# A change to a kernel

A Trainium2 kernel in raw Bass. Each change is traced through the code before it is run; then its result is given, and at the end why.

## The inputs

From the reference program:

~~~python
kernel_name = 'mk_conv_attn_hybrid_d2_conv_nhwc128_r4_824e5c'
~~~

The reference program's inputs, by name, type and shape:

~~~text
x: float32 [16, 16, 16, 32]
L0_conv_w_qkv: float32 [32, 384]
L0_conv_w_out: float32 [128, 32]
L0_conv_b_out: float32 [32]
L0_conv_g_ln: float32 [32]
L0_conv_b_ln: float32 [32]
L1_attn_Wq: float32 [32, 32]
L1_attn_Wk: float32 [32, 32]
L1_attn_Wv: float32 [32, 32]
L1_ffn_W: float32 [32, 32]
L1_ffn_V: float32 [32, 32]
L1_ffn_gamma: float32 [32]
L1_ffn_beta: float32 [32]
~~~

## The kernel

This version passes the check below. Parts that the changes do not touch are left out, as marked.

~~~python
from contextlib import ExitStack
import numpy as np
import concourse.bass as bass
from concourse import mybir
ALU = mybir.AluOpType
ACT = mybir.ActivationFunctionType
F32 = mybir.dt.float32
BF16 = mybir.dt.bfloat16
I32 = mybir.dt.int32
AX_X = mybir.AxisListType.X
P = 128
def conv_attn_rnn(nc, x, w_qkv, w_out, b_out, g_ln, b_ln, w_q, w_k, w_v, w_ffn, v_ffn, gamma, beta, out):
    B, HH, WW, C = x.shape
    T = HH * WW
    G = P // C
    R = B // G
    HALVES = T // P
    HEADS = w_out.shape[0] // C
    TW = HALVES * P
    RC = G * HALVES * C
    ATTN_SCALE = float(C) ** -0.5
    MASKED = -1e30
    EPS = 1e-5
    assert (P, G, R, HALVES, HEADS) == (128, 4, 4, 2, 4)
    STRIDE = 4
    CHUNKS = T // STRIDE
    WARM = 12
    LEAD = WARM // STRIDE
    STEPS = WARM + STRIDE
    CHAINS = 2
    RPC = R // CHAINS
    AGREE = 2.0 ** -20
    with ExitStack() as ctx:
        def sb(name, shape, dt=F32):
            return ctx.enter_context(nc.sbuf_tensor(name, shape, dt))
        def sem(name):
            return ctx.enter_context(nc.semaphore(name))
        bank = [ctx.enter_context(nc.psum_tensor(f"bank{i}", [P, 512], F32)) for i in range(8)]
        x_tok = sb("x_tok", [P, R, HALVES, G, C])
        wqkv4 = sb("wqkv4", [P, 3 * P])
# ... lines 41 to 58 left out
        vT_bd = sb("vT_bd", [P, P])
        score_bd = sb("score_bd", [P, P])
        ident = sb("ident", [P, P])
        ident_b = sb("ident_b", [P, P], BF16)
        rep_id = sb("rep_id", [C, G, C])
        negid_b = sb("negid_b", [P, P], BF16)
# ... lines 65 to 77 left out
        xnT = sb("xnT", [P, R, TW])
# ... lines 79 to 81 left out
        qmax_b = sb("qmax_b", [P, R, HALVES, G, HEADS], BF16)
        kmax_b = sb("kmax_b", [P, R, G], BF16)
        qshift = sb("qshift", [P, R, P], BF16)
        kshift = sb("kshift", [P, R, P], BF16)
# ... lines 86 to 90 left out
        z4 = sb("z4", [P, R, G * HALVES, HEADS * C])
# ... lines 92 to 102 left out
        tnT_b = sb("tnT_b", [P, R, TW], BF16)
        uT = sb("uT", [P, R, TW])
        uT_b = sb("uT_b", [P, R, TW], BF16)
        v1 = sb("v1", [P, R, HALVES, G, C + 1])
        smax_b = sb("smax_b", [P, R, HALVES, G], BF16)
        sshift = sb("sshift", [P, R, P], BF16)
        probsT = eqk[:, :, :, 0:3 * P]
        psum_r = sb("psum_r", [P, R, G * HALVES])
        attn = sb("attn", [P, R, G * HALVES, C])
        t2 = sb("t2", [P, R, G * HALVES, C])
        tn2T = sb("tn2T", [P, R, TW])
# ... lines 114 to 119 left out
        wxn = sb("wxn", [P, STRIDE, R, CHUNKS])
        ys = sb("ys", [P, R, CHUNKS, STRIDE])
        warm = sb("warm", [P, WARM, R, CHUNKS])
# ... lines 123 to 126 left out
        state = sb("state", [P, R, STRIDE])
# ... lines 128 to 135 left out
        s_rows = sem("s_rows")
# ... lines 137 to 153 left out
        s_negA = sem("s_negA")
        s_shA = sem("s_shA")
        s_qk = sem("s_qk")
        s_expA = sem("s_expA")
        s_gram = sem("s_gram")
        s_gramS = sem("s_gramS")
# ... lines 160 to 162 left out
        s_z4 = sem("s_z4")
# ... lines 164 to 171 left out
        s_tnT = sem("s_tnT")
# ... lines 173 to 181 left out
        s_st = sem("s_st")
        s_expB = sem("s_expB")
        s_pv = sem("s_pv")
        s_attn = sem("s_attn")
        s_T2 = sem("s_T2")
        s_tn2T = sem("s_tn2T")
        s_wx = sem("s_wx")
# ... lines 189 to 192 left out
        s_bnrs = sem("s_bnrs")
        s_wxn = sem("s_wxn")
        s_zero = sem("s_zero")
        s_pre = [sem(f"s_pre{c}") for c in range(CHAINS)]
        s_y = [sem(f"s_y{c}") for c in range(CHAINS)]
        s_yT = sem("s_yT")
        s_fin = sem("s_fin")
        s_stored = sem("s_stored")
# ... lines 201 to 204 left out
        s_state = sem("s_state")
        s_kept = sem("s_kept")
        def batches(dram, r, h):
            rows = dram.rearrange("(g r) (h q) w c -> r h (q w) g c", g=G, h=HALVES)
            return rows[r, h]
        def step_by_step(engine):
            engine.wait_ge(s_flag, 1)
            return engine.If(engine.value_load(again[0:1, 0:1], min_val=0, max_val=P) > 0)
        block = ctx.enter_context(nc.Block())
        @block.sync
        def _(sp):
            for r in range(R):
                for h in range(HALVES):
                    sp.dma_start(x_tok[:, r, h], batches(x, r, h)).then_inc(s_x[r], 16)
            sp.dma_start(wout_sb[:], w_out).then_inc(s_wout, 16)
            sp.dma_start(brow[C:C + 1, :], b_out.rearrange("(a c) -> a c", a=1)).then_inc(s_wout, 16)
            def store(time):
                for r in range(R):
                    sp.wait_ge(s_fin, time * R + r + 1)
                    for h in range(HALVES):
                        sp.dma_start(batches(out, r, h), out_tok[:, r, h]).then_inc(s_stored, 16)
            store(0)
            with step_by_step(sp):
                store(1)
                sp.wait_ge(s_stored, 2 * 16 * R * HALVES)
            sp.wait_ge(s_stored, 16 * R * HALVES)
# ... lines 231 to 233 left out
            def link(ins):
                count[0] += 1
                ins.then_inc(s_pool, 1)
                pool.wait_ge(s_pool, count[0])
            def select(t, op, fill, base, pattern, mult=1):
                return pool.affine_select(out=t, in_=t, compare_op=op, fill=fill, base=base,
                                          pattern=pattern, channel_multiplier=mult)
# ... lines 241 to 248 left out
            def gn(r):
                pool.wait_ge(s_gnve, r + 1)
                pool.tensor_tensor(gn_rs[:, r:r + 1], gn_ve[:, r:r + 1], halfneg[:, 0:1], ALU.pow).then_inc(s_gnrs, 1)
# ... lines 252 to 281 left out
            def heads(r):
                pool.wait_ge(s_z4, G * (r + 1))
                link(pool.tensor_tensor(z4[:, r, :, 0:2 * C], z4[:, r, :, 0:2 * C], z4[:, r, :, 2 * C:4 * C], ALU.add))
                pool.tensor_tensor(z[:, r], z4[:, r, :, 0:C], z4[:, r, :, C:2 * C], ALU.add).then_inc(s_z, 1)
                pool.wait_ge(s_z, r + 1)
                pool.tensor_tensor(zg[:, r], z[:, r], gln_bc[:, None, :].broadcast_to([P, 8, C]),
                                   ALU.mult).then_inc(s_zg, 1)
# ... lines 289 to 322 left out
        def _(act):
# ... lines 324 to 331 left out
            def evac(dst, src, ready, n, done):
                act.wait_ge(ready, n)
                act.copy(dst, src).then_inc(done, 1)
# ... lines 335 to 339 left out
            def exp_a(r):
                for g in range(G):
                    act.wait_ge(s_qk, r * G + g + 1)
                    act.activation(eqk[:, r, g], bank[g][:], ACT.Exp).then_inc(s_expA, 1)
# ... lines 344 to 346 left out
            def square_z(r):
                act.wait_ge(s_z, r + 1)
                act.activation(sq[:, 0, r], z[:, r], ACT.Square).then_inc(s_sq[0], 1)
            def gram_out(r):
                evac(gram[:, r], bank[4][0:C + 1, :], s_gram, r + 1, s_gramS)
            def project(r):
                evac(tnT[:, r], bank[5][:, 0:TW], s_T, r + 1, s_tnT)
                evac(uT[:, r], bank[6][:, 0:TW], s_u, r + 1, s_uT)
                evac(v1[:, r, :, :, 0:C], bank[6][:, 256:512].rearrange("p (h g c) -> p h g c", h=2, g=G),
                     s_u, r + 1, s_v1)
            def exp_b(r):
                for g in range(G):
                    act.wait_ge(s_st, r * G + g + 1)
                    act.activation(probsT[:, r, g], bank[g][:, 0:3 * P], ACT.Exp).then_inc(s_expB, 1)
            def finish(r):
                evac(tn2T[:, r], bank[4][:, 0:TW], s_T2, r + 1, s_tn2T)
                evac(wxT[:, r], bank[4][:, 0:TW], s_wx, r + 1, s_wxS)
            def square_1(r):
                square(1, tc[:, 0], r)
            def square_2(r):
                square(2, tc[:, 1], r)
            exp_a(0)
            gram_out(0)
            for r in range(1, R):
                exp_a(r)
                square_z(r - 1)
                if r == R - 1:
                    project(0)
                    project(1)
                gram_out(r)
                if r < R - 1:
                    square_1(r - 1)
            square_z(3)
            square_1(2)
            exp_b(0)
            project(2)
            square_1(3)
            exp_b(1)
            square_2(0)
            project(3)
            exp_b(2)
            square_2(1)
            finish(0)
            exp_b(3)
            square_2(2)
            finish(1)
            square_2(3)
            finish(2)
            finish(3)
            for s in range(STEPS):
                j0 = max(0, LEAD - s // STRIDE)
                for c in range(CHAINS):
                    rr = slice(c * RPC, (c + 1) * RPC)
                    dst = warm[:, s, rr, j0:] if s < WARM else ys[:, rr, :, s - WARM]
                    if s == 0:
                        act.wait_ge(s_wxn, 1)
                        src = wxn[:, 0, rr, 0:CHUNKS - j0]
                    else:
                        act.wait_ge(s_pre[c], s)
                        src = bank[2 * c + s % 2][:, 0:RPC * CHUNKS].rearrange("p (r j) -> p r j", r=RPC)[:, :, j0:]
                    if s == 0 and c == 0:
                        act.wait_ge(s_rows, 2)
                    act.activation(dst, src, ACT.Sigmoid).then_inc(s_y[c], 1)
            with step_by_step(act):
                with act.Fori(0, CHUNKS) as j:
                    act.wait_ge(s_kept, j + 1)
                    for m in range(STRIDE):
                        act.wait_ge(s_mm, j * STRIDE + (m + 1))
                        act.activation(state[:, :, m], bank[m][:, 0:R], ACT.Sigmoid).then_inc(s_state, 1)
        @block.vector
        def _(dve):
            count = [0]
            def link(ins):
                count[0] += 1
                ins.then_inc(s_dve, 1)
                dve.wait_ge(s_dve, count[0])
# ... lines 423 to 451 left out
            def weights():
# ... lines 453 to 476 left out
                dve.tensor_copy(wvT_bd[:], bank[2][:, P:2 * P])
                dve.tensor_copy(wT_bd[:], bank[2][:, 2 * P:3 * P])
                dve.tensor_copy(vT_bd[:], bank[2][:, 3 * P:4 * P]).then_inc(s_wev, 1)
                dve.memset(v1[:, :, :, :, C:], 1.0)
                dve.memset(warm[:, :, :, 0:LEAD], 0.0).then_inc(s_rows, 1)
            def max_a(r):
                for g in range(G):
                    dve.wait_ge(s_maxA, r * G + g + 1)
                    dve.tensor_reduce(qmax_b[:, r, :, g, :],
                                      bank[g][:, 0:256].rearrange("p (h e d) -> p h e d", h=2, d=C), AX_X, ALU.max)
                    dve.tensor_reduce(kmax_b[:, r, g:g + 1], bank[g][:, 256:512], AX_X, ALU.max).then_inc(s_redA, 1)
            def shift_a(r):
                dve.wait_ge(s_negA, r + 1)
                dve.tensor_copy(qshift[0:32, r], bank[7][0:32, 0:P])
                dve.tensor_copy(kshift[0:G, r], bank[7][0:G, P:2 * P]).then_inc(s_shA, 1)
            def contexts(r):
                m = [bank[5 + half][:, 0:272].rearrange("p (g n) -> p g n", g=2) for half in range(2)]
                for half in range(2):
                    dve.wait_ge(s_ctx, 2 * r + half + 1)
                    ins = dve.reciprocal(ksum_r[:, r, 2 * half:2 * half + 2], m[half][:, :, P])
                link(ins)
                for g in range(G):
                    ins = dve.scalar_tensor_tensor(
                        out=ctxo[:, r, g, 0:P], in0=m[g // 2][:, g % 2, 0:P], scalar=ksum_r[:, r, g:g + 1],
                        in1=blockmask[:].rearrange("p h c -> p (h c)"), op0=ALU.mult, op1=ALU.mult)
                    if g % 2:
                        ins.then_inc(s_ctxS, 1)
            def heads(r):
                for g in range(G):
                    dve.wait_ge(s_out, r * G + g + 1)
                    o = bank[(7, 4)[g % 2]][:, 0:264].rearrange("p (h n) -> p h n", h=2)
                    rq = qsum_r[:, r, g].rearrange("p (h e) -> p h e", h=2)
                    link(dve.reciprocal(rq, o[:, :, P:P + HEADS]))
                    dve.tensor_tensor(z4[:, r].rearrange("p (h g) (e c) -> p g h e c", h=2, e=HEADS)[:, g],
                                      o[:, :, 0:P].rearrange("p h (e c) -> p h e c", e=HEADS),
                                      rq[:, :, :, None].broadcast_to([P, 2, HEADS, C]), ALU.mult).then_inc(s_z4, 1)
            def bc(t):
                return t[:, :, None].broadcast_to([P, G * HALVES, C])
            def variance(n, r):
                dve.wait_ge(s_sq[n], r + 1)
                link(dve.tensor_reduce(ln_sum[:, n, r], sq[:, n, r], AX_X, ALU.add))
                dve.tensor_scalar(ln_ve[:, n, r], ln_sum[:, n, r], 1.0 / C, EPS, ALU.mult, ALU.add).then_inc(s_ve[n], 1)
# ... lines 519 to 522 left out
            def normalize(n, r):
                dve.wait_ge(s_rs[n], r + 1)
                dve.tensor_tensor(tn[:, n - 1, r].rearrange("p h g c -> p (h g) c"), tc[:, n - 1, r],
                                  bc(ln_rs[:, n, r]), ALU.mult).then_inc(s_tn[n - 1], 1)
            def gain(r):
                dve.wait_ge(s_rs[0], r + 1)
                dve.wait_ge(s_zg, r + 1)
                link(dve.tensor_tensor(zg[:, r], zg[:, r], bc(ln_rs[:, 0, r]), ALU.mult))
                dve.wait_ge(s_xb, r + 1)
                link(dve.tensor_tensor(t1[:, r], zg[:, r], xb[:, r], ALU.add))
                center(1, t1, r)
            def max_b(r):
                for g in range(G):
                    dve.wait_ge(s_maxB, r * G + g + 1)
                    dve.tensor_reduce(smax_b[:, r, 0, g:g + 1], bank[g][:, 0:P], AX_X, ALU.max)
                    dve.tensor_reduce(smax_b[:, r, 1, g:g + 1], bank[g][:, P:3 * P], AX_X, ALU.max).then_inc(s_redB, 1)
            def shift_b(r):
                dve.wait_ge(s_negB, r + 1)
                dve.tensor_copy(sshift[0:8, r], bank[5][0:8, 0:P]).then_inc(s_shB, 1)
            def attend(r):
                dve.wait_ge(s_pv, r + 1)
                pv = bank[7][:, 0:264].rearrange("p (k n) -> p k n", n=C + 1)
                link(dve.reciprocal(psum_r[:, r], pv[:, :, C]))
                dve.tensor_tensor(attn[:, r], pv[:, :, 0:C], bc(psum_r[:, r]), ALU.mult).then_inc(s_attn, 1)
                dve.wait_ge(s_attn, r + 1)
                link(dve.tensor_tensor(t2[:, r], attn[:, r], t1[:, r], ALU.add))
                center(2, t2, r)
            def wx_stats(r):
                dve.wait_ge(s_wxS, r + 1)
                link(dve.bn_stats(bn_stats[:, r], wxT[:, r]))
            weights()
            max_a(0)
            shift_a(0)
            for r in range(R):
                if r >= 1:
                    heads(r - 1)
                if r >= 2:
                    normalize(1, r - 2)
                if r + 1 < R:
                    max_a(r + 1)
                if r >= 1:
                    variance(0, r - 1)
                if r + 1 < R:
                    shift_a(r + 1)
                contexts(r)
                if 1 <= r < R - 1:
                    gain(r - 1)
                    variance(1, r - 1)
            max_b(0)
            heads(3)
            shift_b(0)
            gain(2)
            variance(1, 2)
# ... lines 576 to 580 left out
            variance(1, 3)
            normalize(1, 3)
            for r in range(R):
                attend(r)
                if r + 2 < R:
                    max_b(r + 2)
                variance(2, r)
                if r + 2 < R:
                    shift_b(r + 2)
                normalize(2, r)
                if r >= 1:
                    wx_stats(r - 1)
# ... lines 593 to 603 left out
            link(dve.tensor_tensor(bn_sc[:, 4:5], bn_sc[:, 1:2], gam4, ALU.mult))
            link(dve.tensor_tensor(bn_sc[:, 5:6], bn_tot[:, 0:1], bn_sc[:, 4:5], ALU.mult))
            link(dve.tensor_tensor(bn_sc[:, 6:7], bet4, bn_sc[:, 5:6], ALU.subtract))
            for m in range(STRIDE):
                dve.tensor_scalar(wxn[:, m], wxT[:].rearrange("p r (j m) -> p m r j", m=STRIDE)[:, m],
                                  bn_sc[:, 4:5], bn_sc[:, 6:7], ALU.mult, ALU.add).then_inc(s_wxn, 1)
            def residual(time):
                for r in range(R):
                    dve.wait_ge(s_yT, time * R + r + 1)
                    dve.tensor_tensor(
                        out_tok[:, r].rearrange("p h g c -> p (h g c)"), bank[4 + r][:, 0:TW],
                        t2[:, r].rearrange("p k c -> p (k c)"), ALU.add).then_inc(s_fin, 1)
# ... lines 616 to 627 left out
        def _(pe):
            def rows(t, g):
                return t[C * g:C * (g + 1)]
# ... lines 631 to 658 left out
            def max_a(r):
                if r == 0:
                    pe.wait_ge(s_wqkb, 1)
                    pe.wait_ge(s_small4, 1)
                    pe.wait_ge(s_wev, 3)
                else:
                    pe.wait_ge(s_expA, r * G)
                pe.wait_ge(s_xnTb, r + 1)
                for h in range(HALVES):
                    for g in range(G):
                        pe.matmul(bank[g][:, h * P:(h + 1) * P], rows(xnT_b, g)[:, r, h * P:(h + 1) * P],
                                  rows(wqk4_b, g)[:, 0:P], start=True, stop=True)
                for g in range(G):
                    pe.matmul(bank[g][:, 256:512], rows(wqk4_b, g)[:, P:2 * P], rows(xnT_b, g)[:, r, :],
                              start=True, stop=True).then_inc(s_maxA, 1)
            def neg_a(r):
                if r == 0:
                    pe.wait_ge(s_xn1, R)
                    pe.wait_ge(s_const, 2)
                pe.wait_ge(s_redA, G * (r + 1))
                pe.matmul(bank[7][0:32, 0:P], qmax_b[:, r].rearrange("p h g e -> p (h g e)"), negid_b[:],
                          start=True, stop=True)
                pe.matmul(bank[7][0:G, P:2 * P], kmax_b[:, r], negid_b[:], start=True, stop=True).then_inc(s_negA, 1)
            def queries(r):
                for g in range(G):
                    pe.wait_ge(s_redA, r * G + g + 1)
                    pe.matmul(bank[g][:, 0:256], rows(wqkv4, g)[:, 0:P], rows(xnT, g)[:, r, :],
                              start=True, stop=True)
            def keys(r):
                for h in range(HALVES):
                    for g in range(G):
                        pe.matmul(bank[g][:, 256 + h * P:256 + (h + 1) * P], rows(xnT, g)[:, r, h * P:(h + 1) * P],
                                  rows(wqkv4, g)[:, P:2 * P], start=False, stop=True, skip_group_check=True)
            def shifts_a(r):
                pe.wait_ge(s_shA, r + 1)
                for g in range(G):
                    for h in range(HALVES):
                        pe.matmul(bank[g][:, h * P:(h + 1) * P], sel32[:, h * G + g, :], qshift[:, r],
                                  start=False, stop=True, skip_group_check=True)
                    for h in range(HALVES):
                        ins = pe.matmul(bank[g][:, 256 + h * P:256 + (h + 1) * P], sel4[:, g, :], kshift[:, r],
                                        start=False, stop=True, skip_group_check=True)
                    ins.then_inc(s_qk, 1)
            def grams(r):
                if r:
                    pe.wait_ge(s_z4, G * r)
                for g in range(G):
                    pe.wait_ge(s_expA, r * G + g + 1)
                    for h in range(HALVES):
                        ins = pe.matmul(bank[4][0:C + 1, g * P:(g + 1) * P], xn1[:, r, h, g, :],
                                        eqk[:, r, g, 256 + h * P:256 + (h + 1) * P], start=(h == 0), stop=(h == 1))
                ins.then_inc(s_gram, 1)
            def contexts(r):
                pe.wait_ge(s_gramS, r + 1)
                for g in range(G):
                    ins = pe.matmul(bank[5 + g // 2][:, 136 * (g % 2):136 * (g % 2) + P + 1],
                                    gram[:, r, g * P:(g + 1) * P], proj[:], start=True, stop=True)
                    if g % 2:
                        ins.then_inc(s_ctx, 1)
            def outs(r):
                for g in range(G):
                    pe.wait_ge(s_ctxS, 2 * r + g // 2 + 1)
                    if r * G + g >= 2:
                        pe.wait_ge(s_z4, r * G + g - 1)
                    for h in range(HALVES):
                        ins = pe.matmul(bank[(7, 4)[g % 2]][:, h * 132:(h + 1) * 132], eqk[:, r, g, h * P:(h + 1) * P],
                                        ctxo[:, r, g, :], start=True, stop=True)
                    ins.then_inc(s_out, 1)
            def turn(r):
                if r == 1:
                    pe.wait_ge(s_tnT, 1)
                if r == 2:
                    pe.wait_ge(s_ctxS, 2 * R)
                if r >= 2:
                    pe.wait_ge(s_shB, r - 1)
                pe.wait_ge(s_tn[0], r + 1)
                for h in range(HALVES):
                    ins = pe.transpose(bank[5][:, h * P:(h + 1) * P], tn[:, 0, r, h].rearrange("p g c -> p (g c)"),
                                       ident[:])
                ins.then_inc(s_T, 1)
            def project(r):
                if r:
                    pe.wait_ge(s_v1, r)
                pe.wait_ge(s_tnT, r + 1)
                pe.matmul(bank[6][:, 0:TW], score_bd[:], tnT[:, r], start=True, stop=True)
                for h in range(HALVES):
                    ins = pe.matmul(bank[6][:, 256 + h * P:256 + (h + 1) * P], tnT[:, r, h * P:(h + 1) * P],
                                    wvT_bd[:], start=True, stop=True)
                ins.then_inc(s_u, 1)
            def max_b(r):
                if r == 0:
                    pe.wait_ge(s_const, 3)
                pe.wait_ge(s_tnTb, r + 1)
                pe.wait_ge(s_uTb, r + 1)
                if r:
                    pe.wait_ge(s_expB, r * G)
                else:
                    pe.wait_ge(s_expA, R * G)
                for h in range(HALVES):
                    for g in range(G):
                        pe.matmul(bank[g][:, h * P:h * P + (h + 1) * P], rows(uT_b, g)[:, r, h * P:(h + 1) * P],
                                  rows(tnT_b, g)[:, r, 0:(h + 1) * P], start=(h == 0), stop=True,
                                  skip_group_check=(h == 1))
                for g in range(G):
                    for h in range(HALVES):
                        ins = pe.matmul(bank[g][:, 2 * h * P:(2 * h + 1) * P], ident_b[:], mask_ts[:],
                                        start=False, stop=True, skip_group_check=True)
                    ins.then_inc(s_maxB, 1)
            def neg_b(r):
                pe.wait_ge(s_redB, G * (r + 1))
                pe.matmul(bank[5][0:8, 0:P], smax_b[:, r].rearrange("p h g -> p (h g)"), negid_b[:],
                          start=True, stop=True).then_inc(s_negB, 1)
            def scores(r, ks):
                for g in range(G):
                    pe.wait_ge(s_redB, r * G + g + 1)
                    pe.matmul(bank[g][:, 256 * ks:256 * ks + TW - ks * P], rows(tnT, g)[:, r, ks * P:(ks + 1) * P],
                              rows(uT, g)[:, r, ks * P:TW], start=(ks == 0), stop=True,
                              skip_group_check=(ks == 1))
            def masks(r):
                for g in range(G):
                    for ks in range(HALVES):
                        pe.matmul(bank[g][:, 256 * ks:256 * ks + P], ident_b[:], mask_st[:],
                                  start=False, stop=True, skip_group_check=True)
            def shifts_b(r):
                pe.wait_ge(s_shB, r + 1)
                for g in range(G):
                    for ks in range(HALVES):
                        for qs in range(ks, HALVES):
                            at = 256 * ks + (qs - ks) * P
                            ins = pe.matmul(bank[g][:, at:at + P], sel8[:, qs * G + g, :], sshift[:, r],
                                            start=False, stop=True, skip_group_check=True)
                    ins.then_inc(s_st, 1)
            def values(r):
                if r:
                    pe.wait_ge(s_attn, r)
                else:
                    pe.wait_ge(s_z4, G * R)
                pe.wait_ge(s_v1, r + 1)
                for g in range(G):
                    pe.wait_ge(s_expB, r * G + g + 1)
                    for qs in range(HALVES):
                        k = qs * G + g
                        o = bank[7][:, k * (C + 1):(k + 1) * (C + 1)]
                        for ks in range(qs + 1):
                            at = 256 * ks + (qs - ks) * P
                            ins = pe.matmul(o, probsT[:, r, g, at:at + P], v1[:, r, ks, g, :],
                                            start=(ks == 0), stop=(ks == qs))
                ins.then_inc(s_pv, 1)
            def turn_2(r):
                pe.wait_ge(s_tn[1], r + 1)
                if r:
                    pe.wait_ge(s_wxS, r)
                for h in range(HALVES):
                    ins = pe.transpose(bank[4][:, h * P:(h + 1) * P], tn[:, 1, r, h].rearrange("p g c -> p (g c)"),
                                       ident[:])
                ins.then_inc(s_T2, 1)
            def ffn(r):
                pe.wait_ge(s_tn2T, r + 1)
                pe.matmul(bank[4][:, 0:TW], wT_bd[:], tn2T[:, r], start=True, stop=True).then_inc(s_wx, 1)
            max_a(0)
            queries(0)
            neg_a(0)
            keys(0)
            shifts_a(0)
            for r in range(R):
                if r >= 1:
                    outs(r - 1)
                if r + 1 < R:
                    max_a(r + 1)
                    grams(r)
                    queries(r + 1)
                    neg_a(r + 1)
                    contexts(r)
                    keys(r + 1)
                    shifts_a(r + 1)
            turn(0)
            grams(3)
            project(0)
            turn(1)
            project(1)
            pe.wait_ge(s_v1, 2)
            contexts(3)
            max_b(0)
            outs(3)
            scores(0, 0)
            neg_b(0)
            scores(0, 1)
            masks(0)
            shifts_b(0)
            for r in range(R):
                if r >= 1:
                    values(r - 1)
                if r + 1 < R:
                    max_b(r + 1)
                if r + 2 < R:
                    turn(r + 2)
                if r >= 2:
                    turn_2(r - 2)
                if r + 1 < R:
                    scores(r + 1, 0)
                if r + 2 < R:
                    project(r + 2)
                if r >= 2:
                    ffn(r - 2)
                if r + 1 < R:
                    neg_b(r + 1)
                    scores(r + 1, 1)
                    masks(r + 1)
                    shifts_b(r + 1)
            values(3)
            for r in range(2, R):
                turn_2(r)
                ffn(r)
            pe.wait_ge(s_bnin, 1)
            pe.matmul(bank[6][:, 0:2], groupavg[:].rearrange("p g c -> p (g c)"), bn_in[:],
                      start=True, stop=True).then_inc(s_bnp, 1)
            def part(c, s):
                return bank[2 * c + s % 2][:, 0:RPC * CHUNKS].rearrange("p (r j) -> p r j", r=RPC)
            def inputs(c, s):
                j0 = max(0, LEAD - s // STRIDE)
                if s >= 3:
                    pe.wait_ge(s_y[c], s - 1)
                if s < STRIDE:
                    pe.wait_ge(s_wxn, s + 1)
                at = s // STRIDE - LEAD
                pe.matmul(part(c, s)[:, :, j0:], ident[:], wxn[:, s % STRIDE, c * RPC:(c + 1) * RPC, j0 + at:CHUNKS + at],
                          start=True, stop=False)
            for c in range(CHAINS):
                inputs(c, 1)
            for s in range(1, STEPS):
                j0 = max(0, LEAD - s // STRIDE)
                for c in range(CHAINS):
                    pe.wait_ge(s_y[c], s)
                    rr = slice(c * RPC, (c + 1) * RPC)
                    src = warm[:, s - 1, rr, j0:] if s <= WARM else ys[:, rr, :, s - 1 - WARM]
                    pe.matmul(part(c, s)[:, :, j0:], vT_bd[:], src, start=False, stop=True).then_inc(s_pre[c], 1)
                    if s + 1 < STEPS:
                        inputs(c, s + 1)
            def back(time):
                for r in range(R):
                    if time:
                        pe.wait_ge(s_fin, R)
                    else:
                        pe.wait_ge(s_y[r // RPC], STEPS)
                    for h in range(HALVES):
                        js = slice(h * CHUNKS // 2, (h + 1) * CHUNKS // 2)
                        ins = pe.transpose(bank[4 + r][:, h * P:(h + 1) * P],
                                           ys[:, r, js].rearrange("p j m -> p (j m)"), ident[:])
                    ins.then_inc(s_yT, 1)
# ... lines 908 to 910 left out
            with step_by_step(pe):
                with pe.Fori(0, CHUNKS) as j:
                    for m in range(STRIDE):
                        pe.matmul(bank[m][:, 0:R], ident[:], wxn[:, m, :, bass.ds(j, 1)], start=True, stop=False)
                        pe.wait_ge(s_state, j * STRIDE + (m + 1))
                        pe.matmul(bank[m][:, 0:R], vT_bd[:], state[:, :, (m + STRIDE - 1) % STRIDE],
                                  start=False, stop=True).then_inc(s_mm, 1)
                pe.wait_ge(s_kept, CHUNKS + 1)
                back(1)
_INS = ["x", "L0_conv_w_qkv", "L0_conv_w_out", "L0_conv_b_out", "L0_conv_g_ln", "L0_conv_b_ln", "L1_attn_Wq",
        "L1_attn_Wk", "L1_attn_Wv", "L1_ffn_W", "L1_ffn_V", "L1_ffn_gamma", "L1_ffn_beta"]
def kernel(**inputs):
# ... lines 923 to 926 left out
    for name in _INS:
        a = np.ascontiguousarray(inputs[name])
        arrays[f"in_{name}_dram"] = a
        args.append(nc.dram_tensor(f"in_{name}_dram", a.shape, mybir.dt.from_np(a.dtype), kind="ExternalInput").ap())
    shape = np.asarray(inputs["x"]).shape
    args.append(nc.dram_tensor("out_0_dram", shape, F32, kind="ExternalOutput").ap())
# ... lines 933 to 936 left out
~~~

## The check

Each version is built for the chip and then run in the instruction-level simulator with its race detector on. The run must end, and the outputs must be finite and agree with the reference within bounds. A version can fail by a data race, a semaphore race, a deadlock, NaN or inf, wrong values, a read of memory that it has not written, or a refusal by the build. The simulator fills memory that was never written with NaN and refuses most reads of bytes that still belong to an earlier tile.

## Change 1, to the kernel above

~~~diff
--- before.py
+++ after.py
@@ -22,13 +22,11 @@
     MASKED = -1e30
     EPS = 1e-5
     assert (P, G, R, HALVES, HEADS) == (128, 4, 4, 2, 4)
-    STRIDE = 4
+    STRIDE = 8
     CHUNKS = T // STRIDE
     WARM = 12
-    LEAD = WARM // STRIDE
+    LEAD = -(-WARM // STRIDE)
     STEPS = WARM + STRIDE
-    CHAINS = 2
-    RPC = R // CHAINS
     AGREE = 2.0 ** -20
     with ExitStack() as ctx:
         def sb(name, shape, dt=F32):
@@ -103,10 +101,11 @@
         tnT_b = sb("tnT_b", [P, R, TW], BF16)
         uT = sb("uT", [P, R, TW])
         uT_b = sb("uT_b", [P, R, TW], BF16)
-        v1 = sb("v1", [P, R, HALVES, G, C + 1])
+        v1 = sb("v1", [P, R, HALVES, G, 2 * C])
         smax_b = sb("smax_b", [P, R, HALVES, G], BF16)
         sshift = sb("sshift", [P, R, P], BF16)
         probsT = eqk[:, :, :, 0:3 * P]
+        pvT = z4[:].rearrange("p r k c -> p r (k c)")[:, :, 0:2 * TW].rearrange("p r (b t) -> p r b t", b=2)
         psum_r = sb("psum_r", [P, R, G * HALVES])
         attn = sb("attn", [P, R, G * HALVES, C])
         t2 = sb("t2", [P, R, G * HALVES, C])
@@ -182,6 +181,8 @@
         s_st = sem("s_st")
         s_expB = sem("s_expB")
         s_pv = sem("s_pv")
+        s_pvT = sem("s_pvT")
+        s_pvk = sem("s_pvk")
         s_attn = sem("s_attn")
         s_T2 = sem("s_T2")
         s_tn2T = sem("s_tn2T")
@@ -193,8 +194,8 @@
         s_bnrs = sem("s_bnrs")
         s_wxn = sem("s_wxn")
         s_zero = sem("s_zero")
-        s_pre = [sem(f"s_pre{c}") for c in range(CHAINS)]
-        s_y = [sem(f"s_y{c}") for c in range(CHAINS)]
+        s_pre = sem("s_pre")
+        s_y = sem("s_y")
         s_yT = sem("s_yT")
         s_fin = sem("s_fin")
         s_stored = sem("s_stored")
@@ -207,6 +208,9 @@
         def batches(dram, r, h):
             rows = dram.rearrange("(g r) (h q) w c -> r h (q w) g c", g=G, h=HALVES)
             return rows[r, h]
+        def place(s):
+            at = (s - WARM) // STRIDE
+            return (s - WARM) % STRIDE, at, max(0, -at)
         def step_by_step(engine):
             engine.wait_ge(s_flag, 1)
             return engine.If(engine.value_load(again[0:1, 0:1], min_val=0, max_val=P) > 0)
@@ -354,6 +358,9 @@
                 evac(uT[:, r], bank[6][:, 0:TW], s_u, r + 1, s_uT)
                 evac(v1[:, r, :, :, 0:C], bank[6][:, 256:512].rearrange("p (h g c) -> p h g c", h=2, g=G),
                      s_u, r + 1, s_v1)
+            def values_out(r):
+                for b in range(2):
+                    evac(pvT[:, r, b], bank[7][:, b * TW:(b + 1) * TW], s_pv, 2 * r + b + 1, s_pvT)
             def exp_b(r):
                 for g in range(G):
                     act.wait_ge(s_st, r * G + g + 1)
@@ -369,50 +376,53 @@
             gram_out(0)
             for r in range(1, R):
                 exp_a(r)
-                square_z(r - 1)
-                if r == R - 1:
+                if r < R - 1:
+                    gram_out(r)
+                    square_z(r - 1)
+                    square_1(r - 1)
+                else:
+                    square_z(r - 1)
                     project(0)
                     project(1)
-                gram_out(r)
-                if r < R - 1:
-                    square_1(r - 1)
+                    gram_out(r)
             square_z(3)
             square_1(2)
             exp_b(0)
             project(2)
             square_1(3)
             exp_b(1)
+            values_out(0)
+            project(3)
             square_2(0)
-            project(3)
             exp_b(2)
+            values_out(1)
+            finish(0)
             square_2(1)
-            finish(0)
             exp_b(3)
+            values_out(2)
+            finish(1)
             square_2(2)
-            finish(1)
+            values_out(3)
+            finish(2)
             square_2(3)
-            finish(2)
             finish(3)
             for s in range(STEPS):
-                j0 = max(0, LEAD - s // STRIDE)
-                for c in range(CHAINS):
-                    rr = slice(c * RPC, (c + 1) * RPC)
-                    dst = warm[:, s, rr, j0:] if s < WARM else ys[:, rr, :, s - WARM]
-                    if s == 0:
-                        act.wait_ge(s_wxn, 1)
-                        src = wxn[:, 0, rr, 0:CHUNKS - j0]
-                    else:
-                        act.wait_ge(s_pre[c], s)
-                        src = bank[2 * c + s % 2][:, 0:RPC * CHUNKS].rearrange("p (r j) -> p r j", r=RPC)[:, :, j0:]
-                    if s == 0 and c == 0:
-                        act.wait_ge(s_rows, 2)
-                    act.activation(dst, src, ACT.Sigmoid).then_inc(s_y[c], 1)
+                m, at, j0 = place(s)
+                dst = warm[:, s, :, j0:] if s < WARM else ys[:, :, :, s - WARM]
+                if s == 0:
+                    act.wait_ge(s_rows, 2)
+                    act.wait_ge(s_wxn, 1)
+                    src = wxn[:, m, :, 0:CHUNKS - j0]
+                else:
+                    act.wait_ge(s_pre, s)
+                    src = bank[s % 2][:, 0:R * CHUNKS].rearrange("p (r j) -> p r j", r=R)[:, :, j0:]
+                act.activation(dst, src, ACT.Sigmoid).then_inc(s_y, 1)
             with step_by_step(act):
                 with act.Fori(0, CHUNKS) as j:
                     act.wait_ge(s_kept, j + 1)
                     for m in range(STRIDE):
                         act.wait_ge(s_mm, j * STRIDE + (m + 1))
-                        act.activation(state[:, :, m], bank[m][:, 0:R], ACT.Sigmoid).then_inc(s_state, 1)
+                        act.activation(state[:, :, m], bank[m % 4][:, 0:R], ACT.Sigmoid).then_inc(s_state, 1)
         @block.vector
         def _(dve):
             count = [0]
@@ -477,7 +487,8 @@
                 dve.tensor_copy(wvT_bd[:], bank[2][:, P:2 * P])
                 dve.tensor_copy(wT_bd[:], bank[2][:, 2 * P:3 * P])
                 dve.tensor_copy(vT_bd[:], bank[2][:, 3 * P:4 * P]).then_inc(s_wev, 1)
-                dve.memset(v1[:, :, :, :, C:], 1.0)
+                dve.memset(v1[:, :, :, :, C + 1:], 0.0)
+                dve.memset(v1[:, :, :, :, C:C + 1], 1.0)
                 dve.memset(warm[:, :, :, 0:LEAD], 0.0).then_inc(s_rows, 1)
             def max_a(r):
                 for g in range(G):
@@ -487,8 +498,8 @@
                     dve.tensor_reduce(kmax_b[:, r, g:g + 1], bank[g][:, 256:512], AX_X, ALU.max).then_inc(s_redA, 1)
             def shift_a(r):
                 dve.wait_ge(s_negA, r + 1)
-                dve.tensor_copy(qshift[0:32, r], bank[7][0:32, 0:P])
-                dve.tensor_copy(kshift[0:G, r], bank[7][0:G, P:2 * P]).then_inc(s_shA, 1)
+                dve.tensor_copy(qshift[0:32, r], bank[5][0:32, 384:])
+                dve.tensor_copy(kshift[0:G, r], bank[6][0:G, 384:]).then_inc(s_shA, 1)
             def contexts(r):
                 m = [bank[5 + half][:, 0:272].rearrange("p (g n) -> p g n", g=2) for half in range(2)]
                 for half in range(2):
@@ -501,8 +512,8 @@
                         in1=blockmask[:].rearrange("p h c -> p (h c)"), op0=ALU.mult, op1=ALU.mult)
                     if g % 2:
                         ins.then_inc(s_ctxS, 1)
-            def heads(r):
-                for g in range(G):
+            def heads(r, gs):
+                for g in gs:
                     dve.wait_ge(s_out, r * G + g + 1)
                     o = bank[(7, 4)[g % 2]][:, 0:264].rearrange("p (h n) -> p h n", h=2)
                     rq = qsum_r[:, r, g].rearrange("p (h e) -> p h e", h=2)
@@ -540,8 +551,8 @@
                 dve.wait_ge(s_negB, r + 1)
                 dve.tensor_copy(sshift[0:8, r], bank[5][0:8, 0:P]).then_inc(s_shB, 1)
             def attend(r):
-                dve.wait_ge(s_pv, r + 1)
-                pv = bank[7][:, 0:264].rearrange("p (k n) -> p k n", n=C + 1)
+                dve.wait_ge(s_pvk, r + 1)
+                pv = bank[7][:].rearrange("p (k n) -> p k n", n=2 * C)
                 link(dve.reciprocal(psum_r[:, r], pv[:, :, C]))
                 dve.tensor_tensor(attn[:, r], pv[:, :, 0:C], bc(psum_r[:, r]), ALU.mult).then_inc(s_attn, 1)
                 dve.wait_ge(s_attn, r + 1)
@@ -555,21 +566,22 @@
             shift_a(0)
             for r in range(R):
                 if r >= 1:
-                    heads(r - 1)
+                    heads(r - 1, (0, 1))
+                if r + 1 < R:
+                    max_a(r + 1)
+                    shift_a(r + 1)
+                if r >= 1:
+                    heads(r - 1, (2, 3))
                 if r >= 2:
                     normalize(1, r - 2)
-                if r + 1 < R:
-                    max_a(r + 1)
+                contexts(r)
                 if r >= 1:
                     variance(0, r - 1)
-                if r + 1 < R:
-                    shift_a(r + 1)
-                contexts(r)
                 if 1 <= r < R - 1:
                     gain(r - 1)
                     variance(1, r - 1)
             max_b(0)
-            heads(3)
+            heads(3, range(G))
             shift_b(0)
             gain(2)
             variance(1, 2)
@@ -581,12 +593,11 @@
             variance(1, 3)
             normalize(1, 3)
             for r in range(R):
-                attend(r)
                 if r + 2 < R:
                     max_b(r + 2)
+                    shift_b(r + 2)
+                attend(r)
                 variance(2, r)
-                if r + 2 < R:
-                    shift_b(r + 2)
                 normalize(2, r)
                 if r >= 1:
                     wx_stats(r - 1)
@@ -604,7 +615,8 @@
             link(dve.tensor_tensor(bn_sc[:, 4:5], bn_sc[:, 1:2], gam4, ALU.mult))
             link(dve.tensor_tensor(bn_sc[:, 5:6], bn_tot[:, 0:1], bn_sc[:, 4:5], ALU.mult))
             link(dve.tensor_tensor(bn_sc[:, 6:7], bet4, bn_sc[:, 5:6], ALU.subtract))
-            for m in range(STRIDE):
+            for s in range(STRIDE):
+                m = place(s)[0]
                 dve.tensor_scalar(wxn[:, m], wxT[:].rearrange("p r (j m) -> p m r j", m=STRIDE)[:, m],
                                   bn_sc[:, 4:5], bn_sc[:, 6:7], ALU.mult, ALU.add).then_inc(s_wxn, 1)
             def residual(time):
@@ -661,11 +673,11 @@
                     pe.wait_ge(s_wqkb, 1)
                     pe.wait_ge(s_small4, 1)
                     pe.wait_ge(s_wev, 3)
-                else:
-                    pe.wait_ge(s_expA, r * G)
                 pe.wait_ge(s_xnTb, r + 1)
                 for h in range(HALVES):
                     for g in range(G):
+                        if r and h == 0:
+                            pe.wait_ge(s_expA, (r - 1) * G + g + 1)
                         pe.matmul(bank[g][:, h * P:(h + 1) * P], rows(xnT_b, g)[:, r, h * P:(h + 1) * P],
                                   rows(wqk4_b, g)[:, 0:P], start=True, stop=True)
                 for g in range(G):
@@ -676,19 +688,18 @@
                     pe.wait_ge(s_xn1, R)
                     pe.wait_ge(s_const, 2)
                 pe.wait_ge(s_redA, G * (r + 1))
-                pe.matmul(bank[7][0:32, 0:P], qmax_b[:, r].rearrange("p h g e -> p (h g e)"), negid_b[:],
+                pe.matmul(bank[5][0:32, 384:], qmax_b[:, r].rearrange("p h g e -> p (h g e)"), negid_b[:],
                           start=True, stop=True)
-                pe.matmul(bank[7][0:G, P:2 * P], kmax_b[:, r], negid_b[:], start=True, stop=True).then_inc(s_negA, 1)
+                pe.matmul(bank[6][0:G, 384:], kmax_b[:, r], negid_b[:], start=True, stop=True).then_inc(s_negA, 1)
             def queries(r):
                 for g in range(G):
                     pe.wait_ge(s_redA, r * G + g + 1)
                     pe.matmul(bank[g][:, 0:256], rows(wqkv4, g)[:, 0:P], rows(xnT, g)[:, r, :],
                               start=True, stop=True)
-            def keys(r):
-                for h in range(HALVES):
-                    for g in range(G):
-                        pe.matmul(bank[g][:, 256 + h * P:256 + (h + 1) * P], rows(xnT, g)[:, r, h * P:(h + 1) * P],
-                                  rows(wqkv4, g)[:, P:2 * P], start=False, stop=True, skip_group_check=True)
+            def keys(r, h):
+                for g in range(G):
+                    pe.matmul(bank[g][:, 256 + h * P:256 + (h + 1) * P], rows(xnT, g)[:, r, h * P:(h + 1) * P],
+                              rows(wqkv4, g)[:, P:2 * P], start=False, stop=True, skip_group_check=True)
             def shifts_a(r):
                 pe.wait_ge(s_shA, r + 1)
                 for g in range(G):
@@ -701,7 +712,7 @@
                     ins.then_inc(s_qk, 1)
             def grams(r):
                 if r:
-                    pe.wait_ge(s_z4, G * r)
+                    pe.wait_ge(s_z4, G * (r - 1) + 2 if r + 1 < R else G * r)
                 for g in range(G):
                     pe.wait_ge(s_expA, r * G + g + 1)
                     for h in range(HALVES):
@@ -710,16 +721,20 @@
                 ins.then_inc(s_gram, 1)
             def contexts(r):
                 pe.wait_ge(s_gramS, r + 1)
+                if r + 1 < R:
+                    pe.wait_ge(s_shA, r + 2)
                 for g in range(G):
                     ins = pe.matmul(bank[5 + g // 2][:, 136 * (g % 2):136 * (g % 2) + P + 1],
                                     gram[:, r, g * P:(g + 1) * P], proj[:], start=True, stop=True)
                     if g % 2:
                         ins.then_inc(s_ctx, 1)
-            def outs(r):
-                for g in range(G):
+            def outs(r, gs):
+                for g in gs:
                     pe.wait_ge(s_ctxS, 2 * r + g // 2 + 1)
                     if r * G + g >= 2:
                         pe.wait_ge(s_z4, r * G + g - 1)
+                    if g == 3 and r + 2 < R:
+                        pe.wait_ge(s_gramS, r + 2)
                     for h in range(HALVES):
                         ins = pe.matmul(bank[(7, 4)[g % 2]][:, h * 132:(h + 1) * 132], eqk[:, r, g, h * P:(h + 1) * P],
                                         ctxo[:, r, g, :], start=True, stop=True)
@@ -766,6 +781,7 @@
                     ins.then_inc(s_maxB, 1)
             def neg_b(r):
                 pe.wait_ge(s_redB, G * (r + 1))
+                pe.wait_ge(s_tnT, min(r + 2, R))
                 pe.matmul(bank[5][0:8, 0:P], smax_b[:, r].rearrange("p h g -> p (h g)"), negid_b[:],
                           start=True, stop=True).then_inc(s_negB, 1)
             def scores(r, ks):
@@ -788,22 +804,26 @@
                             ins = pe.matmul(bank[g][:, at:at + P], sel8[:, qs * G + g, :], sshift[:, r],
                                             start=False, stop=True, skip_group_check=True)
                     ins.then_inc(s_st, 1)
-            def values(r):
+            def values(r, b):
                 if r:
                     pe.wait_ge(s_attn, r)
                 else:
                     pe.wait_ge(s_z4, G * R)
                 pe.wait_ge(s_v1, r + 1)
-                for g in range(G):
+                for g in (2 * b, 2 * b + 1):
                     pe.wait_ge(s_expB, r * G + g + 1)
-                    for qs in range(HALVES):
-                        k = qs * G + g
-                        o = bank[7][:, k * (C + 1):(k + 1) * (C + 1)]
-                        for ks in range(qs + 1):
-                            at = 256 * ks + (qs - ks) * P
-                            ins = pe.matmul(o, probsT[:, r, g, at:at + P], v1[:, r, ks, g, :],
-                                            start=(ks == 0), stop=(ks == qs))
+                    for ks in range(HALVES):
+                        ins = pe.matmul(bank[7][64 * (g % 2):64 * (g % 2) + 64, b * TW + ks * P:(b + 1) * TW],
+                                        v1[:, r, ks, g, :], probsT[:, r, g, 256 * ks:TW + ks * P],
+                                        start=(ks == 0), stop=(ks == 1))
                 ins.then_inc(s_pv, 1)
+            def values_back(r):
+                pe.wait_ge(s_pvT, 2 * (r + 1))
+                for h in range(HALVES):
+                    for b in range(2):
+                        ins = pe.transpose(bank[7][:, (2 * h + b) * P:(2 * h + b + 1) * P],
+                                           pvT[:, r, b, h * P:(h + 1) * P], ident[:])
+                ins.then_inc(s_pvk, 1)
             def turn_2(r):
                 pe.wait_ge(s_tn[1], r + 1)
                 if r:
@@ -818,19 +838,25 @@
             max_a(0)
             queries(0)
             neg_a(0)
-            keys(0)
+            keys(0, 0)
+            keys(0, 1)
             shifts_a(0)
             for r in range(R):
                 if r >= 1:
-                    outs(r - 1)
+                    outs(r - 1, (0, 1))
                 if r + 1 < R:
                     max_a(r + 1)
                     grams(r)
                     queries(r + 1)
                     neg_a(r + 1)
+                    outs(r - 1, (2,) if r else ())
+                    keys(r + 1, 0)
+                    outs(r - 1, (3,) if r else ())
                     contexts(r)
-                    keys(r + 1)
+                    keys(r + 1, 1)
                     shifts_a(r + 1)
+                else:
+                    outs(r - 1, (2, 3))
             turn(0)
             grams(3)
             project(0)
@@ -839,7 +865,7 @@
             pe.wait_ge(s_v1, 2)
             contexts(3)
             max_b(0)
-            outs(3)
+            outs(3, range(G))
             scores(0, 0)
             neg_b(0)
             scores(0, 1)
@@ -847,59 +873,61 @@
             shifts_b(0)
             for r in range(R):
                 if r >= 1:
-                    values(r - 1)
+                    values(r - 1, 0)
                 if r + 1 < R:
                     max_b(r + 1)
+                if r >= 1:
+                    values(r - 1, 1)
                 if r + 2 < R:
                     turn(r + 2)
                 if r >= 2:
                     turn_2(r - 2)
                 if r + 1 < R:
                     scores(r + 1, 0)
+                if r + 1 < R:
+                    neg_b(r + 1)
+                if r >= 1:
+                    values_back(r - 1)
                 if r + 2 < R:
                     project(r + 2)
                 if r >= 2:
                     ffn(r - 2)
                 if r + 1 < R:
-                    neg_b(r + 1)
                     scores(r + 1, 1)
                     masks(r + 1)
                     shifts_b(r + 1)
-            values(3)
+            values(3, 0)
+            values(3, 1)
+            values_back(3)
             for r in range(2, R):
                 turn_2(r)
                 ffn(r)
             pe.wait_ge(s_bnin, 1)
             pe.matmul(bank[6][:, 0:2], groupavg[:].rearrange("p g c -> p (g c)"), bn_in[:],
                       start=True, stop=True).then_inc(s_bnp, 1)
-            def part(c, s):
-                return bank[2 * c + s % 2][:, 0:RPC * CHUNKS].rearrange("p (r j) -> p r j", r=RPC)
-            def inputs(c, s):
-                j0 = max(0, LEAD - s // STRIDE)
+            def part(s):
+                return bank[s % 2][:, 0:R * CHUNKS].rearrange("p (r j) -> p r j", r=R)
+            def inputs(s):
+                m, at, j0 = place(s)
                 if s >= 3:
-                    pe.wait_ge(s_y[c], s - 1)
+                    pe.wait_ge(s_y, s - 1)
                 if s < STRIDE:
                     pe.wait_ge(s_wxn, s + 1)
-                at = s // STRIDE - LEAD
-                pe.matmul(part(c, s)[:, :, j0:], ident[:], wxn[:, s % STRIDE, c * RPC:(c + 1) * RPC, j0 + at:CHUNKS + at],
-                          start=True, stop=False)
-            for c in range(CHAINS):
-                inputs(c, 1)
+                pe.matmul(part(s)[:, :, j0:], ident[:], wxn[:, m, :, j0 + at:CHUNKS + at], start=True, stop=False)
+            inputs(1)
             for s in range(1, STEPS):
-                j0 = max(0, LEAD - s // STRIDE)
-                for c in range(CHAINS):
-                    pe.wait_ge(s_y[c], s)
-                    rr = slice(c * RPC, (c + 1) * RPC)
-                    src = warm[:, s - 1, rr, j0:] if s <= WARM else ys[:, rr, :, s - 1 - WARM]
-                    pe.matmul(part(c, s)[:, :, j0:], vT_bd[:], src, start=False, stop=True).then_inc(s_pre[c], 1)
-                    if s + 1 < STEPS:
-                        inputs(c, s + 1)
+                j0 = place(s)[2]
+                src = warm[:, s - 1, :, j0:] if s <= WARM else ys[:, :, :, s - 1 - WARM]
+                pe.wait_ge(s_y, s)
+                pe.matmul(part(s)[:, :, j0:], vT_bd[:], src, start=False, stop=True).then_inc(s_pre, 1)
+                if s + 1 < STEPS:
+                    inputs(s + 1)
             def back(time):
                 for r in range(R):
                     if time:
                         pe.wait_ge(s_fin, R)
                     else:
-                        pe.wait_ge(s_y[r // RPC], STEPS)
+                        pe.wait_ge(s_y, STEPS)
                     for h in range(HALVES):
                         js = slice(h * CHUNKS // 2, (h + 1) * CHUNKS // 2)
                         ins = pe.transpose(bank[4 + r][:, h * P:(h + 1) * P],
@@ -911,9 +939,9 @@
             with step_by_step(pe):
                 with pe.Fori(0, CHUNKS) as j:
                     for m in range(STRIDE):
-                        pe.matmul(bank[m][:, 0:R], ident[:], wxn[:, m, :, bass.ds(j, 1)], start=True, stop=False)
+                        pe.matmul(bank[m % 4][:, 0:R], ident[:], wxn[:, m, :, bass.ds(j, 1)], start=True, stop=False)
                         pe.wait_ge(s_state, j * STRIDE + (m + 1))
-                        pe.matmul(bank[m][:, 0:R], vT_bd[:], state[:, :, (m + STRIDE - 1) % STRIDE],
+                        pe.matmul(bank[m % 4][:, 0:R], vT_bd[:], state[:, :, (m + STRIDE - 1) % STRIDE],
                                   start=False, stop=True).then_inc(s_mm, 1)
                 pe.wait_ge(s_kept, CHUNKS + 1)
                 back(1)
~~~

### Trace

1. The diff, hunk by hunk.
- `STRIDE` 4 to 8, so `CHUNKS` is 32, `LEAD` 2 and `STEPS` 20. `CHAINS` and `RPC` go.
- `v1` rows grow to 64. `pvT` is a view of `z4`. `s_pvT` and `s_pvk` are new; `s_pre` and `s_y` become single semaphores; `place(s)` is new.
- ACT: `values_out` reads bank 7. `gram_out`, `square_z` and `finish` move. The scan uses banks 0 and 1, the fallback `bank[m % 4]`.
- DVE: two memsets on `v1`, `shift_a` from banks 5 and 6, `heads` split, `contexts` ahead of `variance`, `attend` on `s_pvk`, `shift_b` ahead of `attend`, `wxn` in `place` order.
- PE: per-bank `s_expA` waits, `neg_a` to banks 5 and 6, `keys` and `outs` split, new waits in `grams`, `contexts`, `outs` and `neg_b`, `values` in halves, `values_back`, and a one-chain scan.

2. Scan indices. s=0 gives m=4, at=-2, j0=2; s=4 gives 0, -1, 1; s=12 gives 0, 0, 0; s=19 gives m=7. At s=1 the input is `wxn[:, 5, :, 0:30]` and the output has 30 columns per r. Is an unwritten `warm` column read? At s=4 column 1 of `warm[:, 3]` is read, and at s=12 column 0 of `warm[:, 11]`; `memset(warm[:, :, :, 0:LEAD], 0.0)` covers both. `wxn` is produced in the order 4,5,6,7,0,1,2,3, which matches `s_wxn >= s + 1`.

3. Scan banks. `inputs(s)` rewrites bank s%2, last read by ACT at step s-2, whose increment makes `s_y` s-1. That is the wait for s>=3; at s=2, bank 0 has had no scan reader. In `back`, 16 chunks times 8 steps is 128. In the fallback, before m=4 reuses bank 0 PE has waited for `s_state` through m=3, which covers state 2, so bank 0 has been read.

4. Space and alias. `v1` grows from 4224 to 8192 bytes, while `warm` shrinks from 12288 to 6144, so no space question arises. `pvT[:, r]` covers the first 512 of 1024 floats of `z4[:, r]`. Could ACT overwrite `z4` while Pool reads it? `square_z(3)` waits for `s_z >= 4` before any `values_out`, and `s_z` follows the second Pool add that reads `z4`. The printed readers are closed.

5. Banks 5 and 6 in the first phase. `neg_a(r+1)` writes columns 384:512. `contexts(r)` writes columns 0:265 after `s_shA >= r + 2`, hence after the DVE reads. Does `neg_a(r+1)` meet DVE `contexts(r-1)`? It waits for `s_redA >= 4(r+2)`, signalled by `max_a(r+1)`, queued after those reads on DVE, whose queue is strict FIFO in the Trainium skill (TensorE page). `shifts_a` separates successive `neg_a` calls. The first use after the setup depends on lines left out and is not judged.

6. Banks 4 and 7 in the first phase, at r=1. `outs(0,(0,1))` fills 7 and 4, and `grams(1)` waits for `s_z4 >= 2`. `outs(0,2)` waits for 1, and `outs(0,3)` waits for `s_z4 >= 2` and `s_gramS >= 2`. At r=3 `grams(3)` waits for 12, after `outs(2,(2,3))`. Every reuse of these banks has its wait.

7. Does the split cause a cycle? `outs(0,3)` needs ACT `gram_out(1)`, now before `square_z(0)`, which would need heads 2 and 3. At r=3 `square_z(2)` needs only `outs(2,...)`, which has no `s_gramS` wait. DVE `contexts(3)` needs PE past `turn(1)`; that needs `normalize(1,1)`, which is before it. No printed cycle; Pool's order is partly unseen.

8. Second phase, at r=1. `neg_b(2)` needs `s_tnT` 4. ACT must first do `values_out(0)`, which needs `s_pv` 2, and `values(0,1)` is already ahead on PE. `values_back(0)` needs `s_pvT` 2, then `attend(0)` runs. At r=2, `values(1,0)` needs `s_attn` 1, which is available. At r=3, `values_back(2)` needs `exp_b(3)` from `shifts_b(3)`, already issued. The tail closes: `values(3)`, `values_out(3)`, `values_back(3)`, `finish(2)`.

9. Layout. Each `values` matmul has 64 stationary columns and writes partitions 0:64 or 64:128. ks=0 covers 256 columns and ks=1 the upper 128, from `probsT` 256:384, matching the old `at`. `values_back` puts group g, half h at slot 4h+g, the old k. Column C holds the sum, and the columns after it are memset to 0. A later start clears bits, not data, and earlier sums are finished. The ks=1 matmul continues only part of the ks=0 region without `skip_group_check`; how the builder treats that is not shown.

10. Bank 7 across engines. After b=0, PE raises `s_pv` to 2r+1, and ACT may run `evac(pvT[:, r, b], bank[7][:, b * TW:(b + 1) * TW], s_pv, 2 * r + b + 1, s_pvT)` for b=0. PE then writes columns 256:512 of the same bank in `values(r, 1)`. What holds PE back until that read ends? Its waits are `s_attn >= r` (at r=0 `s_z4 >= 16` instead), `s_v1 >= r + 1` and `s_expB`; none follows the b=0 copy. `s_pvT` is waited for only in `values_back`.
For r=0, `max_b(2)` sits between and waits for `s_expB >= 8`, but ACT issues `values_out(0)` right after that exp, so it gives no order.
For r=3 the two halves are adjacent. Both PE `values(3,0)` and ACT's `square_2(2)` follow `attend(2)`, so ACT can reach the b=0 copy while PE is in b=1.
The bytes are disjoint, but the bank and all four quadrants are shared. The Trainium skill's PSUM page says that a TensorE write and a ScalarE read in one bank and quadrant collide even at disjoint columns, and asks for semaphore guards by bank and quadrant. That order is missing for every r.

11. Remaining bank 7 order: `values_back(r)` waits for both copies, DVE reads after `s_pvk`, and `values(r+1, 0)` waits for `s_attn`. Those are closed.

12. Weighing. Scan indices, aliasing, layout and printed semaphore counts hold. The single fault is the unguarded half-bank overlap on bank 7 between `values(r, 1)` and the first `values_out` copy. If only bytes are compared, the version would pass; a check that counts bank conflicts should report it. The partial accumulation region is a lesser doubt. The forecast is a data race through a PSUM bank conflict, with real uncertainty.

Verdict before the run: it fails with a data race (chance of passing: 45 in 100).

### Result

The version failed with a data race.

~~~text
PsumBankConflict: PSUM bank conflict (core 0): PE WRITE(bank7) and the earlier Activation READ(bank7) both use PSUM bank 7, partitions 0-31, and nothing orders them: the earlier instruction is Activation instruction #62 and engine PE is only synchronized with Activation instructions through #61.
Prior Instruction I-408 : ACT TensorCopy wait:S[s_pv]>=1 out=[dt.float32@z4_set:[[4096, 128], [1, 256]]] in=[dt.float32@bank7_set:[[512, 128], [1, 256]]]  update:S[s_pvT]++1
Current Instruction I-1672 :  PE Matmult wait:S[s_expB]>=3 out=[dt.float32@bank7_set+256:[[512, 64], [1, 256]]] in=[dt.float32@eqk_set+1024:[[8192, 128], [1, 256]], dt.float32@v1_set+128:[[2048, 128], [1, 64]]] start_tensor_calc=True stop_tensor_calc=False tile_size=(128, 64) tile_position=(0, 0) 
  Fil
~~~

## Trying a fix

Step 10 found it: PE Matmult I-1672, `values(0, 1)` at `s_expB` 3, writes bank 7 columns 256:512 unordered with Activation I-408, the b=0 copy of columns 0:256 released by `s_pv` 1. Both copies need both halves written first. The message is cut at its end.

~~~diff
--- before.py
+++ after.py
@@ -361,5 +361,5 @@
             def values_out(r):
                 for b in range(2):
-                    evac(pvT[:, r, b], bank[7][:, b * TW:(b + 1) * TW], s_pv, 2 * r + b + 1, s_pvT)
+                    evac(pvT[:, r, b], bank[7][:, b * TW:(b + 1) * TW], s_pv, 2 * (r + 1), s_pvT)
             def exp_b(r):
                 for g in range(G):
~~~

Both copies now follow the last `values(r, 1)` matmul, and `values_back` still waits for both copies. No cycle appears: `values(r, 1)` and the intervening `max_b(r + 2)` need only work that ACT issues before `values_out(r)`. The run reached the second phase, so the first-phase bank moves look ordered. Hidden risks remain in the scan, the fallback and the left-out lines that use `warm`, `CHUNKS` or `s_y`. Chance of passing: 84 in 100.

The patched version passed the check.

The run confirms that the new wait orders both copies after both halves of `values`, with no deadlock; the patched version was not run on a chip. It cures the fault. The try says that both copies need both halves written first, which is stricter than the rule: the other order, with PE waiting for the first copy before `values(r, 1)`, would order the pair too, but was not run. The patch gives up draining the first half before the second is written; the write in halves, the two copies and `values_back` stay. The producers of `s_tnTb` and `s_uTb` are left out, so the forecast's point about `max_b(r + 2)` rests partly on the run. No printed line shows another place to mend.

## Why change 1 failed

The deciding rule is in the Trainium skill's PSUM page: accesses by two engines to one bank and quadrant must be ordered, at disjoint columns too.

Before the change, what `values` wrote to bank 7 had one reader, DVE in `attend`. It waited for `s_pv` at `r + 1`, raised once after all of `values(r)`, and the next `values` waited for `s_attn`. Those writes and reads therefore never overlapped.

A chip would be harmed whenever the two overlap: the skill page reports `PSUM_COLLISION` and wrong data for colliding readers. The overlap on a chip was not run.

The trace in hindsight. Step 10 decided it, and step 11's order around bank 7 holds: `values_back(r)` still waits for both copies in the patched version.

Step 12's doubt whether only bytes are compared is settled: the checker counts the bank. Step 9's doubt about the partial accumulation region is settled for the build and simulator, since the patched version keeps those `values` matmuls. Steps 5 and 7 left the setup and part of Pool's order open, as left-out lines; the passing run shows no fault there.

To carry over. When one PSUM bank is filled in halves and another engine drains the first half, check that the drain and the write of the second half are ordered, either one first; disjoint columns give no protection within one bank and quadrant.
